# A change to a kernel

A Trainium2 kernel in raw Bass. Each change is traced through the code before it is run; then its result is given, and at the end why.

## The inputs

From the reference program:

~~~python
kernel_name = 'mk_gnn_resnorm_d2_gnn_r32_7e04f8'
~~~

The reference program's inputs, by name, type and shape:

~~~text
x: float32 [3125, 128]
src: int32 [53125]
dst: int32 [53125]
edge_attr_64: float32 [53125, 64]
L0_gnn_Wq: float32 [128, 128]
L0_gnn_bq: float32 [128]
L0_gnn_Wk: float32 [128, 128]
L0_gnn_bk: float32 [128]
L0_gnn_Wv: float32 [128, 128]
L0_gnn_bv: float32 [128]
L0_gnn_Wo: float32 [128, 128]
L0_gnn_bo: float32 [128]
L0_gnn_g1: float32 [128]
L0_gnn_b1: float32 [128]
L0_gnn_g2: float32 [128]
L0_gnn_b2: float32 [128]
L0_gnn_W1: float32 [128, 512]
L0_gnn_bf1: float32 [512]
L0_gnn_W2: float32 [512, 128]
L0_gnn_bf2: float32 [128]
L1_gnn_Wq: float32 [128, 128]
L1_gnn_bq: float32 [128]
L1_gnn_Wk: float32 [128, 128]
L1_gnn_bk: float32 [128]
L1_gnn_Wv: float32 [128, 128]
L1_gnn_bv: float32 [128]
L1_gnn_We: float32 [64, 128]
L1_gnn_Wskip: float32 [128, 128]
L1_gnn_bskip: float32 [128]
L1_gnn_g1: float32 [128]
L1_gnn_b1: float32 [128]
L1_gnn_g2: float32 [128]
L1_gnn_b2: float32 [128]
L1_gnn_Wf1: float32 [128, 512]
L1_gnn_bf1: float32 [512]
L1_gnn_Wf2: float32 [512, 128]
L1_gnn_bf2: float32 [128]
~~~

## The kernel

This version passes the check below. Parts that the changes do not touch are left out, as marked.

~~~python
from contextlib import ExitStack
import concourse.bass as bass
from concourse import mybir
F32 = mybir.dt.float32
BF16 = mybir.dt.bfloat16
I32 = mybir.dt.int32
U32 = mybir.dt.uint32
U8 = mybir.dt.uint8
ACT = mybir.ActivationFunctionType
ALU = mybir.AluOpType
AX = mybir.AxisListType
ENG = mybir.EngineType
ds = bass.ds
P = 128
N = 3125
E = 53125
D = 128
H = 8
C = D // H
FF = 512
ED = 64
NB = 26
NP = NB * P
J = 16
G = 26
T = J * G
EP = T * P
CH = G * P
TK = 4
TP = T // TK
BW = 10 * D
BIG = 3e38
START = 32
EPS = 1e-5
SLOTS = 3
ROW = 2 * (J + 1)
def build(nc, a, out):
    kv_table = nc.dram_tensor("kv_table", (NP, 2 * D), F32, kind="Internal").ap()
    rel_dram = nc.dram_tensor("rel_dram", (G, J * P), BF16, kind="Internal").ap()
    block_dram = nc.dram_tensor("block_dram", (G, J), I32, kind="Internal").ap()
    gate_dram = nc.dram_tensor("gate_dram", (G, ROW), F32, kind="Internal").ap()
    edge_gates = nc.dram_tensor("edge_gates", (J, 4, CH), U8, kind="Internal").ap()
    with ExitStack() as ctx:
        def sb(name, shape, dt=F32):
            return ctx.enter_context(nc.sbuf_tensor(name, shape, dt))
        def sem(name):
            return ctx.enter_context(nc.semaphore(name))
        X = sb("X", [P, NP])
        Y = sb("Y", [P, NP])
        QT = sb("QT", [P, NP + P])
        AGG = sb("AGG", [P, NP + P])
        KV = sb("KV", [P, SLOTS, J, 2 * D])
        OHT = sb("OHT", [P, 2, 2, 8 * P])
        OH = sb("OH", [P, J * P])
        REL = sb("REL", [P, J * P], BF16)
        PR = sb("PR", [P, 2, 512])
        EA = sb("EA", [2 * ED, J // 2 * P])
        GATES = sb("GATES", [P, 4 * CH + 4], U8)
        FIRST, SAMER, LOOP1 = [GATES[:, n * CH:(n + 1) * CH] for n in range(3)]
        SAME = GATES[:, 3 * CH:4 * CH + 4]
        GA = sb("GA", [P, SLOTS, P + 1], BF16)
        GF = sb("GF", [P, SLOTS, P], BF16)
# ... lines 63 to 67 left out
        iota_row = sb("iota_row", [P, P])
# ... lines 69 to 77 left out
        BIAS = sb("BIAS", [3, BW], BF16)
# ... lines 79 to 87 left out
        GB = sb("GB", [P, 4, D])
        MEAN = sb("MEAN", [P, NB])
        RS = sb("RS", [P, NB])
        SD = sb("SD", [P, NB])
        BN = sb("BN", [P, NB, 6])
        TMP = sb("TMP", [P, 768])
        Ls = sb("Ls", [P, P])
        FW = sb("FW", [P, P])
        MX = sb("MX", [P, P])
        DS = sb("DS", [P, P + 1])
        PT = sb("PT", [P, P + 1])
        PM = sb("PM", [P, P])
        SUG = sb("SUG", [P, P + 32])
        SU, gain = SUG[:, 0:P], SUG[:, P + 31:P + 32]
        ZB = sb("ZB", [P, P])
        AL = sb("AL", [P, P])
# ... lines 104 to 111 left out
        RCD = sb("RCD", [P, J])
        RCS = sb("RCS", [P, SLOTS, J])
        PC = sb("PC", [P, 4])
        PS = [ctx.enter_context(nc.psum_tensor(f"PS{b}", [P, 512], F32)) for b in range(8)]
# ... lines 116 to 125 left out
        bias_lo = Y[0:3, 512:960].bitcast(BF16)
        bias_rest = Y[0:3, 960:960 + 896]
        dst_edge = OHT[:, 1, 1, 0:T].bitcast(I32)
        prep = kv_flat[:, 2 * J * 2 * D:3 * J * 2 * D]
        dst_first = prep[:, 0:T].bitcast(I32)
        dstC = prep[0:TP, 512:1026].bitcast(I32)
        srcC = prep[0:TP, 1026:1538].bitcast(I32)
        relC = prep[0:TP, 1538:1794].bitcast(BF16)
        blkC = prep[0:TP, 1794:1798].bitcast(I32)
        firstC, samerC, loopC, sameC = [prep[0:TP, 1798 + n * P:1798 + (n + 1) * P].bitcast(U8) for n in range(4)]
        countC = prep[0:TP, 2310:2822]
        passC = prep[0:TP, 2822:2826]
        seen_rows, pass_rows, own_seen = [prep[0:TP, 2832 + n * 420:2832 + n * 420 + T + 1] for n in range(3)]
        seenC = prep[0:TP, 4092:4096]
        own_tiles = Y[0:TP, 0:T]
        count_rows, same_rows = PS[4][0:TP, 0:T], PS[5][0:TP, 0:T]
        last_dst = Y[0:G, 1900:1916].bitcast(I32)
        prev_dst = Y[0:G, 1916:1932].bitcast(I32)
        same_tile = Y[0:G, 1932:1948]
        gate_rows = Y[0:G, 1948:1948 + ROW]
        tiles = lambda x: x.rearrange("p (k e) -> p k e", k=TK)
        slots = lambda x: x.rearrange("p (h j) -> p h j", j=J + 1)
        max_col, sum_col = max_before[:, 31:32], sum_before[:, 31:32]
        gain_at_d = PS[6][:, P:P + J]
        logits_t, alpha_t = PS[6][:, 0:P], PS[7][:, 0:P]
        S = {n: sem(n) for n in """x_loaded x2_loaded dst_loaded dste_loaded gates_in first_weights weights_loaded
            rel_stored block_loaded gate_stored edges_stored edges_loaded
            rel_loaded gate_loaded out_stored""".split()}
        counts = """we_zeroed consts_made rel_made gate_made prep_step kv_copied kv_free gates_made loops_step seen_step
            pool_go sp_go stat_step moment_step var_ready sd_ready rs_ready
            xn_ready tp_ready ht_ready proj_ready q_made x_kept
            ln_affine ln_last att_ready res_ready hidden_ready gelu_ready ffn_ready ffn_added
            shift_made out_made out2_made bias_made bias_step warmed x_summed x_shifted x_out batch_step
            oht_ready oht2_step oht2_ready qe_ready prod_done e_ready e_used l_ready lt_ready
            fwd_done bwd_done max_turned carry_row max_kept max_back shift_done d_ready exp_ready
            gain_done weight_done sum_done total_done sums_turned zrow_done sums_kept sums_back zin_done z_done inv_done
            alpha_done rc_done rcd_done at_ready rce_ready rcs_ready oh_ready pv_ready agg_ready
            pc_ready act_col count_turned ga_ready
            """.split()
        S.update((n, sem(n)) for n in counts)
        def values(row, at, n, engine, most):
            return nc.values_load_multi_w_load_instructions(row[0:1, ds(at, n)], engines=(engine,), min_val=0, max_val=most,
                                                               skip_runtime_bounds_check_because="they come from dst, which holds indices of nodes")[1]
        def pipelined(eng, *stages, slots=2, unroll=4):
            top = max(ahead for f, ahead in stages)
            def step(n, first, k):
                for f, ahead in stages:
                    if first is None or 0 <= first + ahead < NB:
                        f(n + ahead, (k + ahead) % slots)
            for n in range(-top, 0):
                step(n, n, n)
            trips = (NB - top) // unroll
            with eng.Fori(0, trips) as i:
# ... lines 179 to 182 left out
        def blocks(eng, f, first=0, end=NB, unroll=4):
            trips = (end - first) // unroll
            with eng.Fori(0, trips) as i:
                for k in range(unroll):
                    f(i * unroll + (first + k), (first + k) % 2)
            for n in range(first + unroll * trips, end):
                f(n, n % 2)
        def done(name, n):
            return S[name], n + START
        def rounds(f, eng):
            f(0, 0, soft=False, sums=False)
            f(1, 1, sums=False)
            with eng.Fori(0, 7) as i:
                for k in range(3):
                    f(i * 3 + (2 + k), 2 + k, i)
            f(23, 23)
            f(24, 24)
            f(25, 25, more=False)
            f(26, 26, logits=False, more=False)
            f(27, 27, logits=False, soft=False, more=False)
# ... lines 203 to 209 left out
            def __init__(self, eng, name):
                self.eng, self.s, self.n = eng, S[name], 0
            def run(self, ins):
                ins.then_inc(self.s, 1)
                self.n += 1
                self.eng.wait_ge(self.s, self.n + START)
        block = ctx.enter_context(nc.Block())
        @block.sync
        def _(sp):
# ... lines 219 to 226 left out
            sp.dma_start(dst_edge, a["dst_edge"]).then_inc(S["dste_loaded"], 16)
            sp.dma_start(dst_first, row(a["dst_first"]).broadcast_to([P, T])).then_inc(S["dste_loaded"], 16)
            sp.dma_start(prev_dst, a["dst_ends"][0]).then_inc(S["gates_in"], 16)
            sp.dma_start(last_dst, a["dst_ends"][1]).then_inc(S["gates_in"], 16)
            sp.dma_start(first_row[:, :], row(a["dst_first"])).then_inc(S["block_loaded"], 16)
            sp.wait_ge(*done("rel_made", 2))
            sp.dma_start(flat(rel_dram).rearrange("(p n) -> p n", p=TP), relC).then_inc(S["rel_stored"], 16)
            sp.dma_start(flat(block_dram).rearrange("(p n) -> p n", p=TP), blkC).then_inc(S["rel_stored"], 16)
            sp.wait_ge(*done("gate_made", 3))
            sp.dma_start(gate_dram, gate_rows).then_inc(S["gate_stored"], 16)
            sp.wait_ge(*done("loops_step", 13))
            for n, gate in enumerate((firstC, samerC, loopC, sameC)):
                sp.dma_start(bass.AP(edge_gates.tensor, n * CH, [[P, G], [TK * 4 * CH, J // TK], [4 * CH, TK], [1, P]]),
# ... lines 240 to 246 left out
            for l in range(2):
                def store(n, k):
                    sp.wait_ge(*done("kv_copied", n + (l * NB + 1)))
                    sp.sem_inc(S["sp_go"], 1)
                    sp.dma_start(kv_table[ds(n * P, P), :], kv_out[k]).then_inc(kv_stored[k], 16)
                def stored(n, k):
                    sp.wait_ge(kv_stored[k], n * 4 + (16 - 4 * k + 16 * kv_uses[k] * l))
                    sp.sem_inc(S["kv_free"], 1)
                def indices(n, c, i=0):
                    s, u = c % SLOTS, i + (c // SLOTS + uses[c % SLOTS] * l)
                    if l or c >= SLOTS:
                        sp.wait_ge(gathered[s][1], u * 128)
                    sp.sem_inc(S["sp_go"], 1)
                    sp.dma_start(idx[:, s, :], a["src_batch"][ds(n, 1), :, :].rearrange("a p j -> (a p) j")).then_inc(idx_loaded[s], 16)
                def places(n):
                    sp.wait_ge(*done("oht_ready", n * 2 + 2 * G * l))
                    sp.wait_ge(*done("oht2_ready", n * 2 + 2 * G * l))
                    sp.sem_inc(S["sp_go"], 1)
                    sp.dma_start(REL[:, :], rel_dram[ds(n, 1), :].broadcast_to([P, J * P])).then_inc(S["rel_loaded"], 16)
                def row_gates(n):
                    sp.wait_ge(*done("carry_row", n + G * l))
                    sp.sem_inc(S["sp_go"], 1)
                    sp.dma_start(gates[:, :], gate_dram[ds(n, 1), :].broadcast_to([P, ROW])).then_inc(S["gate_loaded"], 16)
                def features(n, hh):
                    sp.wait_ge(*done("e_ready", n * 4 + (2 * hh - 2)))
                    sp.sem_inc(S["sp_go"], 1)
                    sp.dma_start(EA[:, hh * 4 * P:(hh + 1) * 4 * P], a["edge_batch"][ds(n, 1), :, hh * 4 * P:(hh + 1) * 4 * P]
                                 .rearrange("a p j -> (a p) j")).then_inc(ea_loaded[hh], 16)
# ... lines 275 to 283 left out
                def round(n, c, i=0):
                    if c + 3 < G:
                        indices(n + 3, c + 3, i)
                    if l and c + 1 < G:
                        features(n + 1, 0)
                    if c:
                        row_gates(n)
                    if l and c + 1 < G:
                        features(n + 1, 1)
                    if c + 2 < G:
                        places(n + 2)
# ... lines 295 to 301 left out
            for b0, b1 in ((0, DVE_OUT // 2), (DVE_OUT, (DVE_OUT + full) // 2), (DVE_OUT // 2, DVE_OUT), ((DVE_OUT + full) // 2, full)):
                if b1 <= DVE_OUT:
                    sp.wait_ge(*done("out_made", b1))
                else:
                    sp.wait_ge(*done("out2_made", (NB if b1 == full else b1) - DVE_OUT))
                sp.dma_start(out[b0 * P:b1 * P, :].rearrange("(b p) d -> p b d", p=P),
                             Y[:, b0 * P:b1 * P].rearrange("p (b d) -> p b d", b=b1 - b0)).then_inc(S["out_stored"], 16)
# ... lines 309 to 311 left out
        def _(pool):
            g = nc.gpsimd
            g.memset(We[:, :], 0.0).then_inc(S["we_zeroed"], 1)
            g.memset(ones[:, :], 1.0).then_inc(S["consts_made"], 1)
            g.memset(ones3[:, :], 1.0).then_inc(S["consts_made"], 1)
            g.memset(one_col[:, :], 1.0).then_inc(S["consts_made"], 1)
            g.memset(ident[:, :], 0.0).then_inc(S["consts_made"], 1)
            g.memset(hsel[:, :], 1.0).then_inc(S["consts_made"], 1)
            g.memset(max_row[:, :], 0.0).then_inc(S["consts_made"], 1)
            g.memset(sum_rows[:, :], 0.0).then_inc(S["consts_made"], 1)
            g.memset(SUG[:, :], 0.0).then_inc(S["consts_made"], 1)
            g.memset(QT[:, NP:NP + P], 0.0).then_inc(S["consts_made"], 1)
            g.memset(minus_big[:, :], -BIG).then_inc(S["consts_made"], 1)
            pool.wait_ge(*done("consts_made", 10))
            g.affine_select(out=ident[:, :], in_=ident[:, :], compare_op=ALU.not_equal, fill=1.0,
                            base=0, pattern=[[-1, P]], channel_multiplier=1).then_inc(S["consts_made"], 1)
            by_head = hsel[:, :].rearrange("p (h c) -> p h c", h=H)
            g.affine_select(out=by_head, in_=by_head, compare_op=ALU.is_ge, fill=0.0,
                            base=0, pattern=[[-C, H], [0, C]], channel_multiplier=1).then_inc(S["consts_made"], 1)
            g.iota(iota_row[:, :], pattern=[[1, P]], base=0, channel_multiplier=0,
                   allow_small_or_imprecise_dtypes=True).then_inc(S["consts_made"], 1)
            g.iota(minus_part[:, :], pattern=[[-P, 2]], base=0, channel_multiplier=-1,
                   allow_small_or_imprecise_dtypes=True).then_inc(S["consts_made"], 1)
            g.iota(iota_part[:, :], pattern=[[P, 2]], base=0, channel_multiplier=1,
                   allow_small_or_imprecise_dtypes=True).then_inc(S["consts_made"], 1)
            pool.wait_ge(*done("consts_made", 12))
            g.affine_select(out=by_head, in_=by_head, compare_op=ALU.is_ge, fill=0.0,
                            base=C - 1, pattern=[[C, H], [0, C]], channel_multiplier=-1).then_inc(S["consts_made"], 1)
            g.memset(own_tiles, 1.0).then_inc(S["gates_made"], 1)
            g.memset(SAME[:, CH:CH + 4], 0).then_inc(S["gates_made"], 1)
            by_tile = own_tiles.rearrange("p (q k) -> p q k", k=TK)
            pool.wait_ge(*done("gates_made", 1))
            g.affine_select(out=by_tile, in_=by_tile, compare_op=ALU.is_equal, fill=0.0,
                            base=0, pattern=[[-1, TP], [0, TK]], channel_multiplier=1).then_inc(S["gates_made"], 1)
            g.memset(AGG[:, :], 0.0).then_inc(S["gates_made"], 1)
            pool.wait_ge(S["weights_loaded"], 16 * WEIGHTS)
            for l in range(2):
                if l:
                    def keep(n, k):
                        pool.wait_ge(*done("xn_ready", n + (2 * NB + 1)))
                        pool.sem_inc(S["pool_go"], 1)
                        g.tensor_copy(X[:, ds(n * P, P)], xn[k]).then_inc(S["x_kept"], 1)
# ... lines 354 to 356 left out
                def gather(n, c, i=0):
                    s, u = c % SLOTS, i + (c // SLOTS + 1 + uses[c % SLOTS] * l)
                    pool.wait_ge(idx_loaded[s], u * 16)
                    for hh in range(2):
                        pool.wait_ge(*done("agg_ready", n * 4 + (4 * G * l + 2 * hh + 2 - 4 * SLOTS)))
                        pool.sem_inc(S["pool_go"], 1)
                        for j in range(hh * 8, hh * 8 + 8):
                            g.indirect_dma_start(KV[:, s, j, :], None, kv_table,
                                                 bass.IndirectOffsetOnAxis(ap=idx[:, s, j:j + 1], axis=0)).then_inc(gathered[s][hh], 16)
# ... lines 366 to 370 left out
                if l:
                    x3 = X[:, :].rearrange("p (n d) -> p n d", n=NB)
                    g.tensor_tensor(x3, x3, GB[:, 3, :].unsqueeze(1).broadcast_to([P, NB, D]), ALU.add).then_inc(S["x_shifted"], 1)
                if l == 0:
                    def sum_residuals(n, k):
                        pool.wait_ge(*done("res_ready", n + 1))
                        at = ds(n * P, P)
                        pool.sem_inc(S["pool_go"], 1)
                        g.tensor_tensor(X[:, at], X[:, at], Y[:, at], ALU.add).then_inc(S["x_summed"], 1)
                    blocks(pool, sum_residuals)
                else:
                    def affine(n, k):
                        at = ds(n * P, P)
                        pool.wait_ge(*done("xn_ready", n + (3 * NB + 1)))
                        pool.sem_inc(S["pool_go"], 1)
                        g.tensor_tensor(Y[:, at], Y[:, at], GB[:, 0, :], ALU.mult).then_inc(S["ln_affine"], 1)
                        pool.wait_ge(*done("ln_affine", n * 3 + 1))
                        pool.wait_ge(*done("tp_ready", n + (3 * NB - 1)))
                        pool.sem_inc(S["pool_go"], 1)
                        g.tensor_tensor(hN[k], Y[:, at], GB[:, 1, :], ALU.add).then_inc(S["ln_affine"], 1)
                        pool.wait_ge(*done("ln_affine", n * 3 + 2))
                        pool.sem_inc(S["pool_go"], 1)
                        g.tensor_tensor(Y[:, at], Y[:, at], GB[:, 1, :], ALU.add).then_inc(S["ln_affine"], 1)
                    blocks(pool, affine)
                    def scale_last(n, k):
                        pool.wait_ge(*done("xn_ready", n + (4 * NB + 1)))
                        pool.wait_ge(*done("x_out", n - 1))
                        g.tensor_tensor(hN[k], xn[k], GB[:, 2, :], ALU.mult).then_inc(S["ln_last"], 1)
                    blocks(pool, scale_last)
        @block.scalar
        def _(act):
            sc = nc.scalar
            warmed = Steps(act, "warmed")
            def warm(function):
                warmed.run(sc.activation(cols[0:1, 7:8], ones[0:1, 0:1], function))
            def roots(n):
                warm(ACT.Sqrt)
                act.wait_ge(*done("var_ready", n))
                sc.activation(SD[:, :], RS[:, :], ACT.Sqrt).then_inc(S["sd_ready"], 1)
            def w(dst, src, name="weights_loaded"):
                act.dma_start(dst, src).then_inc(S[name], 16)
# ... lines 412 to 416 left out
            w(Wo[:, :], a["L0_gnn_Wo"])
            act.wait_ge(*done("we_zeroed", 1))
            for b in range(2):
                w(We[b * ED:(b + 1) * ED, b * D:(b + 1) * D], a["L1_gnn_We"])
# ... lines 421 to 424 left out
            w(GB[:, :, :].rearrange("p a d -> p (a d)"), row(a["L1_affine"]).broadcast_to([P, 4 * D]))
            act.wait_ge(*done("consts_made", 16))
            act.wait_ge(S["first_weights"], 16 * FIRST_WEIGHTS)
            for l in range(2):
                if l == 0:
                    roots(1)
                def turned(n, k):
                    act.wait_ge(*done("tp_ready", n + (2 * NB * l + 1)))
                    act.wait_ge(*done("proj_ready", n + (NB * l - 1)))
                    if l == 0:
                        sc.activation(hT[k % 2], PS[k % 2][:, 0:P], ACT.Identity, bias=gb[:, 1:2], scale=gb[:, 0:1]).then_inc(S["ht_ready"], 1)
                    else:
                        sc.activation(hT[k % 2], PS[k % 2][:, 0:P], ACT.Copy).then_inc(S["ht_ready"], 1)
                def keys_values(n, k):
                    act.wait_ge(*done("q_made", n + (NB * l + 1)))
                    act.wait_ge(*done("kv_free", n + (NB * l - 3)))
                    sc.activation(kv_out[k], PS[2 + k % 2][:, D:3 * D], ACT.Copy).then_inc(S["kv_copied"], 1)
                pipelined(act, (turned, 2), (keys_values, 0), slots=4)
                def one_hots(n):
                    act.wait_ge(S["rel_loaded"], n * 16 + (16 * G * l + 16))
                    act.wait_ge(*done("qe_ready", n * 4 + 4 * G * l))
                    for nf in range(2):
                        sc.activation(OHT[:, 1, nf, :], REL[:, 8 * P:16 * P], ACT.Abs, bias=minus_part[:, nf:nf + 1]).then_inc(S["oht2_step"], 1)
                    for nf in range(2):
                        act.wait_ge(*done("oht2_step", n * 2 + (2 * G * l + nf + 1)))
                        sc.activation(OHT[:, 1, nf, :], OHT[:, 1, nf, :], ACT.Relu, bias=one_col[:, 0:1], scale=-1.0).then_inc(S["oht2_ready"], 1)
# ... lines 451 to 469 left out
                def scale_at_d(n, c):
                    act.wait_ge(*done("rce_ready", n + (G * l + 1)))
                    act.wait_ge(*done("act_col", n * (2 * J) + (2 * T * l - 2 * J)))
                    sc.activation(RCS[:, c % SLOTS, :], gain_at_d, ACT.Copy).then_inc(S["rcs_ready"], 1)
                def exponentials(n):
                    act.wait_ge(*done("d_ready", n * 2 + (2 * G * l + 2)))
                    sc.activation(PT[:, :], DS[:, :], ACT.Exp).then_inc(S["exp_ready"], 1)
                def gates_of(n, c):
                    if l == 0 and c == 0:
                        act.wait_ge(S["edges_loaded"], 16 * H)
                    sc.activation(GA[:, c % SLOTS, :], SAME[:, ds(n * P, P + 1)], ACT.Identity, bias=minus_big[:, 0:1], scale=BIG)                        .then_inc(S["ga_ready"], 1)
                    sc.activation(GF[:, c % SLOTS, :], FIRST[:, ds(n * P, P)], ACT.Identity, bias=minus_big[:, 0:1], scale=BIG)                        .then_inc(S["ga_ready"], 1)
# ... lines 482 to 496 left out
                act.wait_ge(S["rel_stored"], 32)
                act.wait_ge(*done("rel_made", 3))
                act.wait_ge(S["block_loaded"], 32)
                warm(ACT.Exp)
                one_hots(0)
                act.wait_ge(*done("gates_made", 4))
                rounds(round, act)
                roots(2 if l == 0 else 4)
                def gelus(n, k):
                    act.wait_ge(*done("hidden_ready", n + (NB * l + 1)))
                    act.wait_ge(*done("ffn_ready", n + (NB * l - 1)))
                    for c in range(4):
                        sc.activation(gT[k][:, c, :], PS[2 + k][:, c * P:(c + 1) * P], ACT.Gelu,
                                      bias=bf1[l][:, c:c + 1]).then_inc(S["gelu_ready"], 1)
# ... lines 511 to 519 left out
            def normalise_last(n, k):
                at, one = ds(n * P, P), ds(n, 1)
                sc.activation(Y[:, at], X[:, at], ACT.Identity, bias=SD[:, one], scale=RS[:, one]).then_inc(S["out2_made"], 1)
            blocks(act, normalise_last, first=DVE_OUT)
        @block.tensor
        def _(pe):
            te = nc.tensor
            for n in counts:
                pe.sem_inc(S[n], START)
            pe.wait_ge(*done("consts_made", 16))
            pe.wait_ge(*done("loops_step", 7))
            ends = tiles(countC)[:, :, P - 1]
            for k in range(TK):
# ... lines 533 to 538 left out
            for l in range(2):
                Wd = (3 + l) * D
                def turn(n, k):
                    pe.wait_ge(*done("xn_ready", n + (2 * NB * l + 1)))
                    pe.wait_ge(*done("ht_ready", n + (2 * NB * l - 1)))
                    te.transpose(PS[k][:, 0:P], xn[k], ident[:, :]).then_inc(S["tp_ready"], 1)
                def project(n, k):
                    pe.wait_ge(*done("ht_ready", n + (2 * NB * l + 1)))
                    pe.wait_ge(*done("kv_copied", n + (NB * l - 1)))
                    te.matmul(PS[2 + k][:, 0:Wd], ones3[:, :], Bp[l], start=True, stop=False)
                    te.matmul(PS[2 + k][:, 0:Wd], hT[k], Wp[l][:, :], start=False, stop=True).then_inc(S["proj_ready"], 1)
                pipelined(pe, (turn, 2), (project, 0))
                pe.wait_ge(S["block_loaded"], 32)
                pe.wait_ge(*done("q_made", NB * (l + 1)))
                pe.wait_ge(*done("kv_copied", NB * (l + 1)))
                pe.wait_ge(S["weights_loaded"], 16 * WEIGHTS)
                blks = [None] * 8
                def queries_of(n, q):
                    if q % 2 == 0:
                        blks[:] = values(block_row, n * J + 4 * q, 8, ENG.PE, NP - P)
                        pe.wait_ge(*done("oht2_ready" if q // 2 else "oht_ready", n * 2 + (2 * G * l + 2)))
                    pe.wait_ge(*done("prod_done", n * 4 + (4 * G * l + q - 1)))
                    for m in range(4):
                        blk = blks[q % 2 * 4 + m]
                        o = PS[q % 2][:, m * P:(m + 1) * P]
                        e0 = ((4 * q + m) % 8) * P
                        te.matmul(o, OHT[:, q // 2, 0, e0:e0 + P], QT[:, ds(blk, P)], start=True, stop=False)
                        last = te.matmul(o, OHT[:, q // 2, 1, e0:e0 + P], QT[:, ds(blk + P, P)], start=False, stop=True)
                    last.then_inc(S["qe_ready"], 1)
                def edge_part(n, q):
                    if q % 2 == 0:
                        pe.wait_ge(ea_loaded[q // 2], n * 16 + 16)
                    pe.wait_ge(*done("e_used", n * 4 + (q - 1)))
                    for m in range(2):
                        e0 = (2 * q + m) * P
                        last = te.matmul(PS[2 + q % 2][:, 2 * m * D:2 * (m + 1) * D], EA[:, e0:e0 + P], We[:, :], start=True, stop=True)
                    last.then_inc(S["e_ready"], 1)
                def turn_logits(n):
                    pe.wait_ge(*done("l_ready", n * 4 + (4 * G * l + 4)))
                    pe.wait_ge(*done("rcs_ready", n + G * l))
                    te.transpose(logits_t, Ls[:, :], ident[:, :]).then_inc(S["lt_ready"], 1)
                def turn_alpha(n):
                    pe.wait_ge(*done("alpha_done", n + (G * l + 1)))
                    te.transpose(alpha_t, AL[:, :], ident[:, :]).then_inc(S["at_ready"], 1)
                def spread_gains(n):
                    pe.wait_ge(*done("rcd_done", n + (G * l + 1)))
                    te.matmul(gain_at_d, hsel[:, :], RCD[:, :], start=True, stop=True).then_inc(S["rce_ready"], 1)
                def add_up(n, c, q):
                    if q == 0:
                        pe.wait_ge(*done("oh_ready", n * 2 + (2 * G * l + 2)))
                    pe.wait_ge(*done("pv_ready", n * 4 + (4 * G * l + q + 1)))
                    pe.wait_ge(*done("act_col", n * (2 * J) + (2 * T * l + 8 * (q - 1))))
                    for m in range(4):
                        j = 4 * q + m
                        last = te.matmul(PS[4 + q % 2][:, m * P:(m + 1) * P], KV[:, c % SLOTS, j, D:2 * D],
                                         OH[:, j * P:(j + 1) * P], start=True, stop=True)
                    last.then_inc(S["agg_ready"], 1)
# ... lines 596 to 632 left out
                for n in range(NB):
                    k = n % 2
                    pe.wait_ge(*done("res_ready", n + (NB * l - 1)))
                    if l == 0:
                        te.matmul(PS[k][:, 0:P], ones3[:, :], bo, start=True, stop=False)
                        te.matmul(PS[k][:, 0:P], AGG[:, n * P:(n + 1) * P], Wo[:, :], start=False, stop=True).then_inc(S["att_ready"], 1)
                    else:
                        te.transpose(PS[k][:, 0:P], AGG[:, n * P:(n + 1) * P], ident[:, :]).then_inc(S["att_ready"], 1)
                pe.wait_ge(*done("res_ready", NB * (l + 1)))
                def turn2(n, k):
                    if l == 0:
                        pe.wait_ge(*done("xn_ready", n + (NB + 1)))
                    else:
                        pe.wait_ge(*done("ln_affine", n * 3 + 2))
                    pe.wait_ge(*done("ht_ready", n + ((2 * l + 1) * NB - 1)))
                    te.transpose(PS[k][:, 0:P], (hN if l else xn)[k], ident[:, :]).then_inc(S["tp_ready"], 1)
                def widen(n, k):
                    pe.wait_ge(*done("ht_ready", n + ((2 * l + 1) * NB + 1)))
                    pe.wait_ge(*done("gelu_ready", n * 4 + (4 * NB * l - 4)))
                    for c in range(4):
                        last = te.matmul(PS[2 + k][:, c * P:(c + 1) * P], W1[l][:, c * P:(c + 1) * P], hT[k], start=True, stop=True)
                    last.then_inc(S["hidden_ready"], 1)
                def narrow(n, k):
                    pe.wait_ge(*done("gelu_ready", n * 4 + (4 * NB * l + 4)))
                    pe.wait_ge(*done("ffn_added", n + (NB * l - 1)))
                    o = PS[4 + k][:, 0:P]
                    te.matmul(o, ones3[:, :], bf2[l], start=True, stop=False)
                    for c in range(4):
                        last = te.matmul(o, gT[k][:, c, :], W2[l][:, c, :], start=False, stop=(c == 3))
                    last.then_inc(S["ffn_ready"], 1)
# ... lines 663 to 665 left out
        def _(dve):
            v = nc.vector
            def scan(o, gate, data, init, op0, op1):
                return v.tensor_tensor_scan(o, gate, data, init, op0, op1)
            def block_stats(src, n):
                v.bn_stats(BN[:, ds(n, 1), :].rearrange("p a c -> p (a c)"), src[:, ds(n * P, P)]).then_inc(S["stat_step"], 1)
# ... lines 672 to 688 left out
            def normalise(o, src, n):
                return v.tensor_scalar(o, src[:, ds(n * P, P)], MEAN[:, ds(n, 1)], RS[:, ds(n, 1)], ALU.subtract, ALU.mult)
            dve.wait_ge(S["dst_loaded"], 32)
            before_edge, edge_dst, after_edge = [tiles(dstC[:, n:n + TK * P]) for n in range(3)]
            v.tensor_scalar(blkC, edge_dst[:, :, 0], 7, 7, ALU.logical_shift_right, ALU.logical_shift_left).then_inc(S["rel_made"], 1)
            v.tensor_tensor(tiles(sameC), edge_dst, before_edge, ALU.is_equal).then_inc(S["loops_step"], 1)
            v.tensor_tensor(tiles(loopC), edge_dst, tiles(srcC), ALU.is_equal).then_inc(S["loops_step"], 1)
            v.tensor_tensor(tiles(firstC), edge_dst, before_edge[:, :, 0:1].broadcast_to([TP, TK, P]), ALU.is_equal).then_inc(S["loops_step"], 1)
            v.tensor_tensor(passC, edge_dst[:, :, P - 1], before_edge[:, :, 0], ALU.is_equal).then_inc(S["loops_step"], 1)
            dve.wait_ge(*done("rel_made", 1))
            v.tensor_tensor(tiles(relC), edge_dst, blkC.unsqueeze(2).broadcast_to([TP, TK, P]), ALU.subtract).then_inc(S["rel_made"], 1)
            dve.wait_ge(*done("loops_step", 4))
            v.memset(tiles(sameC)[:, :, 0:1], 0).then_inc(S["loops_step"], 1)
            v.memset(tiles(samerC)[:, :, 0:1], 0).then_inc(S["loops_step"], 1)
            dve.wait_ge(*done("loops_step", 5))
            scan(countC, sameC, loopC, 0.0, ALU.mult, ALU.add).then_inc(S["loops_step"], 1)
            v.tensor_copy(tiles(samerC)[:, :, 1:P], tiles(sameC)[:, :, 1:P][:, :, ::-1]).then_inc(S["loops_step"], 1)
            dve.wait_ge(S["dste_loaded"], 32)
            v.tensor_tensor(rel_edge[:, :], dst_edge, dst_first[:, :], ALU.subtract).then_inc(S["rel_made"], 1)
            dve.wait_ge(S["gates_in"], 32)
            v.memset(gate_rows, -BIG).then_inc(S["gate_made"], 1)
            v.tensor_tensor(same_tile, last_dst, prev_dst, ALU.is_equal).then_inc(S["gate_made"], 1)
            dve.wait_ge(*done("gate_made", 2))
            v.tensor_scalar(slots(gate_rows)[:, :, 1:J + 1], same_tile.unsqueeze(1).broadcast_to([G, 2, J]), 1.0, BIG,
                            ALU.subtract, ALU.mult).then_inc(S["gate_made"], 1)
            bias = Steps(dve, "bias_step")
            def split_biases(first, end):
                c, w = slice(first * D, end * D), (end - first) * D
                raw, parts = bias_raw[:, c], BIAS[:, c]
                hi, mid, lo, rest = bias_hi[:, 0:w], bias_mid[:, 0:w], bias_lo[:, 0:w], bias_rest[:, 0:w]
                bias.run(v.tensor_copy(hi, raw))
                bias.run(v.tensor_tensor(rest, raw, hi, ALU.subtract))
                bias.run(v.tensor_copy(mid, rest))
                bias.run(v.tensor_tensor(lo, rest, mid, ALU.subtract))
                bias.run(v.tensor_scalar(parts, hi, ident[0:3, 0:1], None, ALU.mult))
                bias.run(v.scalar_tensor_tensor(parts, mid, ident[0:3, 1:2], parts, ALU.mult, ALU.add))
                bias.run(v.scalar_tensor_tensor(parts, lo, ident[0:3, 2:3], parts, ALU.mult, ALU.add))
                dve.sem_inc(S["bias_made"], 1)
            dve.wait_ge(S["first_weights"], 16 * FIRST_WEIGHTS)
            dve.wait_ge(*done("consts_made", 16))
            v.tensor_reduce(dsel[:, :], ident[:, :].rearrange("p (h j) -> p j h", h=H), AX.X, ALU.add).then_inc(S["prep_step"], 1)
            split_biases(0, 3)
            dve.wait_ge(*done("count_turned", 1))
            dve.wait_ge(*done("gates_made", 3))
            v.memset(seen_rows[:, 0:1], 0.0).then_inc(S["loops_step"], 1)
            v.tensor_copy(pass_rows[:, 0:T], same_rows).then_inc(S["loops_step"], 1)
            dve.wait_ge(*done("loops_step", 10))
            scan(seen_rows[:, 1:T + 1], pass_rows[:, 0:T], count_rows, 0.0, ALU.mult, ALU.add).then_inc(S["loops_step"], 1)
            dve.wait_ge(*done("loops_step", 11))
            v.tensor_tensor(own_seen[:, 0:T], seen_rows[:, 0:T], own_tiles, ALU.mult).then_inc(S["seen_step"], 1)
            dve.wait_ge(*done("seen_step", 1))
            v.tensor_reduce(seenC, own_seen[:, 0:T].rearrange("p (q k) -> p k q", k=TK), AX.X, ALU.add).then_inc(S["seen_step"], 1)
            v.scalar_tensor_tensor(loopC, countC, 1.0, loopC, ALU.is_equal, ALU.mult).then_inc(S["loops_step"], 1)
            dve.wait_ge(*done("loops_step", 12))
            dve.wait_ge(*done("seen_step", 2))
            v.tensor_tensor(tiles(countC), tiles(firstC), seenC.unsqueeze(2).broadcast_to([TP, TK, P]), ALU.mult).then_inc(S["seen_step"], 1)
            dve.wait_ge(*done("seen_step", 3))
            v.tensor_tensor(loopC, loopC, countC, ALU.is_gt).then_inc(S["loops_step"], 1)
            dve.wait_ge(S["x_loaded"], 16)
            blocks(dve, lambda n, k: block_stats(X, n), end=NB // 2, unroll=6)
            dve.wait_ge(S["x2_loaded"], 16)
            blocks(dve, lambda n, k: block_stats(X, n), first=NB // 2, unroll=6)
            inv_std(1)
            for l in range(2):
                def normal(n, k):
                    dve.wait_ge(*done("tp_ready", n + (2 * NB * l - 1)))
                    if l:
                        dve.wait_ge(*done("x_kept", n - 1))
                    normalise(xn[k], X, n).then_inc(S["xn_ready"], 1)
                def queries(n, k):
                    at = ds(n * P, P)
                    dve.wait_ge(*done("proj_ready", n + (NB * l + 1)))
                    if l:
                        dve.wait_ge(*done("x_kept", n + 1))
                        v.tensor_tensor(Y[:, at], PS[2 + k][:, 3 * D:4 * D], X[:, at], ALU.add).then_inc(S["batch_step"], 1)
                    v.tensor_scalar(QT[:, at], PS[2 + k][:, 0:D], 0.25, None, ALU.mult).then_inc(S["q_made"], 1)
                def one_hots1(n):
                    dve.wait_ge(S["rel_loaded"], n * 16 + (16 * G * l + 16))
                    dve.wait_ge(*done("qe_ready", n * 4 + (4 * G * l - 2)))
                    for nf in range(2):
                        yield v.tensor_scalar(OHT[:, 0, nf, :], REL[:, 0:8 * P], iota_part[:, nf:nf + 1], None,
                                              ALU.is_equal).then_inc(S["oht_ready"], 1)
                def add_edges(n, c, i, q):
                    s, u = c % SLOTS, i + (c // SLOTS + 1 + uses[c % SLOTS] * l)
                    if q % 2 == 0:
                        dve.wait_ge(gathered[s][q // 2], u * 128)
                    if l:
                        dve.wait_ge(*done("e_ready", n * 4 + (q + 1)))
                        kv = KV[:, s, 4 * q:4 * q + 4, :].rearrange("p j (t d) -> p j t d", t=2)
                        ep = PS[2 + q % 2][:, :].rearrange("p (j d) -> p j d", j=4).unsqueeze(2).broadcast_to([P, 4, 2, D])
                        v.tensor_tensor(kv, kv, ep, ALU.add).then_inc(S["e_used"], 1)
                def products(n, c, q):
                    if l:
                        dve.wait_ge(*done("e_used", n * 4 + (q + 1)))
                    dve.wait_ge(*done("qe_ready", n * 4 + (4 * G * l + q + 1)))
                    dve.wait_ge(*done("l_ready", n * 4 + (4 * G * l + q - 1)))
                    v.tensor_tensor(PR[:, q % 2, :].rearrange("p (j d) -> p j d", j=4), KV[:, c % SLOTS, 4 * q:4 * q + 4, 0:D],
                                    PS[q % 2][:, :].rearrange("p (j d) -> p j d", j=4), ALU.mult).then_inc(S["prod_done"], 1)
                def add_products(n, q):
                    dve.wait_ge(*done("prod_done", n * 4 + (4 * G * l + q + 1)))
                    if q == 0:
                        dve.wait_ge(*done("lt_ready", n + G * l))
                    v.tensor_reduce(Ls[:, :].rearrange("p (h j) -> p j h", h=H)[:, 4 * q:4 * q + 4, :],
                                    PR[:, q % 2, :].rearrange("p (j h c) -> p j h c", j=4, h=H), AX.X, ALU.add).then_inc(S["l_ready"], 1)
                of = lambda x, n: x[:, ds(n * P, P)]
                def forward_max(n, c):
                    dve.wait_ge(*done("lt_ready", n + (G * l + 1)))
                    dve.wait_ge(*done("ga_ready", n * 2 + (2 * G * l + 2)))
                    scan(FW[:, :], GA[:, c % SLOTS, 0:P], logits_t, -BIG, ALU.add, ALU.max).then_inc(S["fwd_done"], 1)
                def backward_max(n, c):
                    dve.wait_ge(*done("fwd_done", n + (G * l + 1)))
                    scan(MX[:, ::-1], GA[:, c % SLOTS, 1:P + 1][:, ::-1], FW[:, ::-1], -BIG, ALU.add, ALU.max).then_inc(S["bwd_done"], 1)
                by_slot = lambda x: slots(x)[:, :, 1:J + 1]
                earlier = lambda x: slots(x)[:, :, 0:J]
                def turn_max(n):
                    dve.wait_ge(*done("fwd_done", n + (G * l + 1)))
                    dve.wait_ge(*done("max_kept", n + G * l))
                    v.transpose(by_slot(max_row[:, :]), FW[:, P - 32:P]).then_inc(S["max_turned"], 1)
                def carry_max(n):
                    dve.wait_ge(S["gate_loaded"], n * 16 + (16 * G * l + 16))
                    dve.wait_ge(*done("max_turned", n + (G * l + 1)))
                    scan(mrow[:, :], gates[:, :], max_row[:, :], 0.0, ALU.add, ALU.max).then_inc(S["carry_row"], 1)
                def max_back(n):
                    dve.wait_ge(*done("carry_row", n + (G * l + 1)))
                    v.transpose(max_before[:, :], earlier(mrow[:, :])).then_inc(S["max_back"], 1)
                    v.tensor_copy(slots(max_row[:, :])[:, :, 0], slots(mrow[:, :])[:, :, J]).then_inc(S["max_kept"], 1)
                def shifts(n, c):
                    dve.wait_ge(*done("max_back", n + (G * l + 1)))
                    dve.wait_ge(*done("bwd_done", n + (G * l + 1)))
                    v.scalar_tensor_tensor(MX[:, :], GF[:, c % SLOTS, :], max_col, MX[:, :], ALU.add, ALU.max).then_inc(S["shift_done"], 1)
                    dve.wait_ge(*done("shift_done", n + (G * l + 1)))
                    v.tensor_tensor(DS[:, 0:P], logits_t, MX[:, :], ALU.subtract).then_inc(S["d_ready"], 1)
                    v.tensor_scalar(DS[:, P:P + 1], max_col, MX[:, 0:1], 0.0, ALU.subtract, ALU.min).then_inc(S["d_ready"], 1)
                p_of = PT if l else PM
                def segment_sums(n):
                    dve.wait_ge(*done("exp_ready", n + (G * l + 1)))
                    if l == 0:
                        v.scalar_tensor_tensor(PM[:, :], of(LOOP1, n), 1.0, PT[:, 0:P], ALU.add, ALU.mult).then_inc(S["weight_done"], 1)
                    v.tensor_tensor(gain, PT[:, P:P + 1], FIRST[:, ds(n * P + (P - 1), 1)], ALU.mult).then_inc(S["gain_done"], 1)
                    if l == 0:
                        dve.wait_ge(*done("weight_done", n + 1))
                    scan(SU, of(SAME, n), p_of[:, 0:P], 0.0, ALU.mult, ALU.add).then_inc(S["sum_done"], 1)
                def totals(n):
                    dve.wait_ge(*done("sum_done", n + (G * l + 1)))
                    scan(ZB[:, ::-1], of(SAMER, n), SUG[:, P - 1::-1], 0.0, ALU.mult, ALU.max).then_inc(S["total_done"], 1)
                def turn_sums(n):
                    dve.wait_ge(*done("sum_done", n + (G * l + 1)))
                    dve.wait_ge(*done("gain_done", n + (G * l + 1)))
                    dve.wait_ge(*done("sums_kept", n + G * l))
                    v.transpose(by_slot(sum_rows[:, :]), SUG[:, P - 32:P + 32]).then_inc(S["sums_turned"], 1)
                def carry_sum(n):
                    dve.wait_ge(*done("sums_turned", n + (G * l + 1)))
                    scan(zrow[:, :], sum_rows[:, ROW:2 * ROW], sum_rows[:, 0:ROW], 0.0, ALU.mult, ALU.add).then_inc(S["zrow_done"], 1)
                def sums_back(n):
                    dve.wait_ge(*done("zrow_done", n + (G * l + 1)))
                    v.transpose(sum_before[:, :], earlier(zrow[:, :])).then_inc(S["sums_back"], 1)
                    v.tensor_copy(slots(sum_rows[:, 0:ROW])[:, :, 0], slots(zrow[:, :])[:, :, J]).then_inc(S["sums_kept"], 1)
                def alphas(n):
                    dve.wait_ge(*done("sums_back", n + (G * l + 1)))
                    v.tensor_tensor(cols[:, 2:3], sum_col, PT[:, P:P + 1], ALU.mult).then_inc(S["zin_done"], 1)
                    dve.wait_ge(*done("zin_done", n + (G * l + 1)))
                    dve.wait_ge(*done("total_done", n + (G * l + 1)))
                    v.scalar_tensor_tensor(ZB[:, :], of(FIRST, n), cols[:, 2:3], ZB[:, :], ALU.mult, ALU.add).then_inc(S["z_done"], 1)
                    dve.wait_ge(*done("z_done", n + (G * l + 1)))
                    v.reciprocal(ZB[:, :], ZB[:, :]).then_inc(S["inv_done"], 1)
                    dve.wait_ge(*done("inv_done", n + (G * l + 1)))
                    v.tensor_tensor(AL[:, :], p_of[:, 0:P], ZB[:, :], ALU.mult).then_inc(S["alpha_done"], 1)
                    v.scalar_tensor_tensor(cols[:, 3:4], FIRST[:, ds(n * P, 1)], cols[:, 2:3], ZB[:, 0:1], ALU.mult, ALU.mult).then_inc(S["rc_done"], 1)
                def gains(n):
                    dve.wait_ge(*done("rc_done", n + (G * l + 1)))
                    dve.wait_ge(*done("rce_ready", n + G * l))
                    v.tensor_scalar(RCD[:, :], dsel[:, :], cols[:, 3:4], None, ALU.mult).then_inc(S["rcd_done"], 1)
                def windows(n, hh):
                    if hh == 0:
                        dve.wait_ge(*done("agg_ready", n * 4 + 4 * G * l))
                    v.tensor_tensor(OH[:, hh * 8 * P:(hh + 1) * 8 * P].rearrange("p (m n) -> p m n", m=8),
                                    iota_row[:, :].unsqueeze(1).broadcast_to([P, 8, P]),
                                    rel_edge[:, ds(n * J + 8 * hh, 8)].unsqueeze(2).broadcast_to([P, 8, P]),
                                    ALU.is_equal).then_inc(S["oh_ready"], 1)
                def weigh(n, c, q):
                    if q == 0:
                        dve.wait_ge(*done("at_ready", n + (G * l + 1)))
                    v4 = KV[:, c % SLOTS, 4 * q:4 * q + 4, D:2 * D].rearrange("p m (h c) -> p m h c", h=H)
                    at = alpha_t.rearrange("p (h j) -> p j h", h=H)[:, 4 * q:4 * q + 4, :].unsqueeze(3).broadcast_to([P, 4, H, C])
                    v.tensor_tensor(v4, v4, at, ALU.mult).then_inc(S["pv_ready"], 1)
                def round(n, c, i=0, logits=True, soft=True, sums=True, more=True):
                    if logits:
                        add_edges(n, c, i, 0)
                    if soft:
                        forward_max(n - 1, c - 1)
                    if logits:
                        products(n, c, 0)
                    if soft:
                        turn_max(n - 1)
                        backward_max(n - 1, c - 1)
                        carry_max(n - 1)
                    if logits:
                        add_edges(n, c, i, 1)
                        add_products(n, 0)
                    if soft:
                        max_back(n - 1)
# ... lines 890 to 906 left out
                    if logits:
                        add_products(n, 2)
                    if soft:
                        carry_sum(n - 1)
                    if logits:
                        add_edges(n, c, i, 3)
                        products(n, c, 3)
                    if soft:
                        sums_back(n - 1)
                        windows(n - 1, 0)
                        alphas(n - 1)
                        gains(n - 1)
                        windows(n - 1, 1)
                    if logits:
                        add_products(n, 3)
                    if soft:
                        for q in range(4):
                            weigh(n - 1, c - 1, q)
                pipelined(dve, (normal, 3), (queries, 0))
                if l:
                    dve.wait_ge(*done("batch_step", NB))
                    dve.wait_ge(*done("x_kept", NB))
                if l == 0:
                    split_biases(3, 10)
                dve.wait_ge(S["rel_stored"], 32)
                for ins in one_hots1(0):
                    pass
                rounds(round, dve)
                def residual(n, k):
                    at = ds(n * P, P)
                    dve.wait_ge(*done("att_ready", n + (NB * l + 1)))
                    v.tensor_tensor(Y[:, at], PS[k][:, 0:P], (Y if l else X)[:, at], ALU.add).then_inc(S["res_ready"], 1)
                def residual_stats(n, k):
                    dve.wait_ge(*done("res_ready", n + (NB * l + 1)))
                    block_stats(Y, n)
                pipelined(dve, (residual, 1), (residual_stats, 0))
                inv_std(2 if l == 0 else 4)
                def normal2(n, k):
                    if l == 0:
                        dve.wait_ge(*done("tp_ready", n + (NB - 1)))
                        normalise(xn[k], Y, n).then_inc(S["xn_ready"], 1)
                    else:
                        normalise(Y[:, ds(n * P, P)], Y, n).then_inc(S["xn_ready"], 1)
                def turned2(n, k):
                    dve.wait_ge(*done("tp_ready", n + ((2 * l + 1) * NB + 1)))
                    dve.wait_ge(*done("hidden_ready", n + (NB * l - 1)))
                    if l == 0:
                        v.tensor_scalar(hT[k], PS[k][:, 0:P], gb[:, 2:3], gb[:, 3:4], ALU.mult, ALU.add).then_inc(S["ht_ready"], 1)
                    else:
                        v.tensor_copy(hT[k], PS[k][:, 0:P]).then_inc(S["ht_ready"], 1)
                def add_ffn(n, k):
                    at = ds(n * P, P)
                    dve.wait_ge(*done("ffn_ready", n + (NB * l + 1)))
                    if l == 0:
                        dve.wait_ge(*done("x_summed", n + 1))
                        v.tensor_tensor(X[:, at], PS[4 + k][:, 0:P], X[:, at], ALU.add).then_inc(S["ffn_added"], 1)
                    else:
                        dve.wait_ge(*done("ln_affine", n * 3 + 3))
                        v.tensor_tensor(Y[:, at], PS[4 + k][:, 0:P], Y[:, at], ALU.add).then_inc(S["ffn_added"], 1)
                def ffn_stats(n, k):
                    dve.wait_ge(*done("ffn_added", n + (NB * l + 1)))
                    block_stats(Y if l else X, n)
# ... lines 969 to 971 left out
            def normal3(n, k):
                dve.wait_ge(*done("ln_last", n - 1))
                normalise(xn[k], Y, n).then_inc(S["xn_ready"], 1)
            def add_input(n, k):
                at = ds(n * P, P)
                dve.wait_ge(*done("ln_last", n + 1))
                v.tensor_tensor(X[:, at], X[:, at], hN[k], ALU.add).then_inc(S["x_out"], 1)
            def out_stats(n, k):
                dve.wait_ge(*done("x_out", n + 1))
                block_stats(X, n)
# ... lines 982 to 985 left out
DVE_OUT = 14
FIRST_WEIGHTS = 3
WEIGHTS = 11
_SHAPED = ["L0_gnn_Wo", "L0_gnn_W1", "L0_gnn_W2", "L1_gnn_We", "L1_gnn_Wf1", "L1_gnn_Wf2"]
_BIASES = ["L0_gnn_bq", "L0_gnn_bk", "L0_gnn_bv", "L1_gnn_bq", "L1_gnn_bk", "L1_gnn_bv", "L1_gnn_bskip", "L0_gnn_bo",
           "L0_gnn_bf2", "L1_gnn_bf2"]
_AFFINE = ("g1", "b1", "g2", "b2")
def kernel(**inputs):
# ... lines 994 to 1027 left out
    for name, v in arrays.items():
        dt = U32 if name == "src_batch" else mybir.dt.from_np(v.dtype)
        a[name] = nc.dram_tensor(f"in_{name}", v.shape, dt, kind="ExternalInput").ap()
    out = nc.dram_tensor("out_0", (N, D), F32, kind="ExternalOutput").ap()
# ... lines 1032 to 1035 left out
~~~

## The check

Each version is built for the chip and then run in the instruction-level simulator with its race detector on. The run must end, and the outputs must be finite and agree with the reference within bounds. A version can fail by a data race, a semaphore race, a deadlock, NaN or inf, wrong values, a read of memory that it has not written, or a refusal by the build. The simulator fills memory that was never written with NaN and refuses most reads of bytes that still belong to an earlier tile.

## Change 1, to the kernel above

~~~diff
--- before.py
+++ after.py
@@ -147,11 +147,12 @@
         slots = lambda x: x.rearrange("p (h j) -> p h j", j=J + 1)
         max_col, sum_col = max_before[:, 31:32], sum_before[:, 31:32]
         gain_at_d = PS[6][:, P:P + J]
+        iota_psum = PS[7][:, P:2 * P]
         logits_t, alpha_t = PS[6][:, 0:P], PS[7][:, 0:P]
         S = {n: sem(n) for n in """x_loaded x2_loaded dst_loaded dste_loaded gates_in first_weights weights_loaded
             rel_stored block_loaded gate_stored edges_stored edges_loaded
             rel_loaded gate_loaded out_stored""".split()}
-        counts = """we_zeroed consts_made rel_made gate_made prep_step kv_copied kv_free gates_made loops_step seen_step
+        counts = """we_zeroed consts_made rel_made gate_made prep_step kv_copied kv_free gates_made loops_step seen_step iota_kept
             pool_go sp_go stat_step moment_step var_ready sd_ready rs_ready
             xn_ready tp_ready ht_ready proj_ready q_made x_kept
             ln_affine ln_last att_ready res_ready hidden_ready gelu_ready ffn_ready ffn_added
@@ -726,6 +727,7 @@
                 dve.sem_inc(S["bias_made"], 1)
             dve.wait_ge(S["first_weights"], 16 * FIRST_WEIGHTS)
             dve.wait_ge(*done("consts_made", 16))
+            v.tensor_copy(iota_psum, iota_row[:, :]).then_inc(S["iota_kept"], 1)
             v.tensor_reduce(dsel[:, :], ident[:, :].rearrange("p (h j) -> p j h", h=H), AX.X, ALU.add).then_inc(S["prep_step"], 1)
             split_biases(0, 3)
             dve.wait_ge(*done("count_turned", 1))
@@ -860,9 +862,10 @@
                     v.tensor_scalar(RCD[:, :], dsel[:, :], cols[:, 3:4], None, ALU.mult).then_inc(S["rcd_done"], 1)
                 def windows(n, hh):
                     if hh == 0:
+                        dve.wait_ge(*done("iota_kept", 1))
                         dve.wait_ge(*done("agg_ready", n * 4 + 4 * G * l))
                     v.tensor_tensor(OH[:, hh * 8 * P:(hh + 1) * 8 * P].rearrange("p (m n) -> p m n", m=8),
-                                    iota_row[:, :].unsqueeze(1).broadcast_to([P, 8, P]),
+                                    iota_psum.unsqueeze(1).broadcast_to([P, 8, P]),
                                     rel_edge[:, ds(n * J + 8 * hh, 8)].unsqueeze(2).broadcast_to([P, 8, P]),
                                     ALU.is_equal).then_inc(S["oh_ready"], 1)
                 def weigh(n, c, q):
~~~

### Trace

1. Hunks, in order.
 - Hunk 1 adds the view `iota_psum = PS[7][:, P:2 * P]`: bank 7, bytes 512 to 1023 per partition, all four quadrants.
 - Hunk 1 also adds the counter name `iota_kept` to `counts`.
 - Hunk 2 adds a VectorE copy of `iota_row` into `iota_psum`, incrementing `iota_kept`.
 - Hunk 3 makes `windows` wait on `iota_kept` and read `iota_psum` in place of `iota_row`.

2. The new counter. `for n in counts: pe.sem_inc(S[n], START)` raises it by 32, and the copy adds 1. `done("iota_kept", 1)` is 33, reached only with both. The copy runs once, so 33 holds through both layers. One more semaphore joins roughly a hundred, under the 256 on the core, of which some are reserved. Closed by the `pe.sem_inc` line.

3. The copy. `iota_row` is written by GpSimd's `g.iota(iota_row...)`, one of 16 `consts_made` increments. The copy stands after `dve.wait_ge(*done("consts_made", 16))`, that is 48, so its source is complete. The output is fp32 at a 4-byte-aligned address, so VectorE may write it. Nothing printed uses bank 7 that early: the counting rows are in `PS[4]` and `PS[5]`.

4. Operands of `windows`. The inputs are `iota_psum` in PSUM and `rel_edge` in SBUF. One PSUM tensor input is allowed; the broadcast has step 0 in a later dimension, with partitions still from dimension 0. The output `OH` is in SBUF. It is legal.

5. Do the values survive? The other printed user of bank 7 is `alpha_t = PS[7][:, 0:P]`, written by `te.transpose(alpha_t, AL[:, :], ident[:, :])` and read in `weigh`. The transpose writes fp32 columns 0 to 127; the iota occupies 128 to 255. A clearing of `has_written` leaves data alone. Printed projections, FFN and attention outputs use banks 0 to 5. `inv_std` is left out, so its buffers are not judged. On printed lines the iota stays intact, so wrong values do not follow from overwriting.

6. Bytes are disjoint, but is the bank free? The Trainium skill's PSUM page says a TensorE write and a VectorE read in one bank and quadrant at the same time collide even at disjoint columns, and must be guarded by bank. Both accesses here cover all partitions of bank 7, so their order must be found.

7. VectorE order in one round with `soft`: `windows(n - 1, 0)`, `alphas(n - 1)`, `gains(n - 1)`, `windows(n - 1, 1)`, then optional `add_products(n, 3)`, then `weigh`. The first half precedes `alphas`, whose `AL` write increments `alpha_done`. An earlier transpose, for block n-2, is finished because that block's `weigh` waited on `at_ready`. So `windows(n - 1, 0)` is separated from transposes on both sides.

8. The second half. TensorE's `turn_alpha(n - 1)` waits on `alpha_done` only, raised in `alphas`, before `windows(n - 1, 1)` is issued. VectorE meanwhile runs `gains` and then that half, reading bank 7 for 8*128 = 1024 elements per partition. Its next wait on the transpose is `at_ready` in `weigh`, after the read. Nothing in these lines orders the read against the transpose.

9. Could another TensorE wait hold the transpose back? TensorE's `round` is left out, so its order is not guessed. A preceding `turn_logits(n)` would wait on `l_ready` from `add_products(n, 3)`, which follows the window half. Round 26 has `logits=False`, though: no such product exists. There, for block 25, `spread_gains` waits on `rcd_done`, raised before `windows(25, 1)`. The printed wait that covers the second window half is `oh_ready` in `add_up`. `add_up(25)` also needs `pv_ready`, hence `weigh(25)`, hence `at_ready` from `turn_alpha(25)`; it cannot stand before that transpose. So even a favourable order of middle rounds leaves block 25 open, in layer 0 already.

10. First and middle trips. In round 1, `windows(0, 1)` meets `turn_alpha(0)` after `alpha_done` reaches 33; in round 13, `windows(12, 1)` meets `turn_alpha(12)` at 45. Whether these overlap depends on the omitted TensorE order; block 25 does not need it.

11. Hang and uninitialised data. `windows` gains only a satisfied wait, so no cycle arises. The copy precedes every `windows` on the VectorE queue and is awaited through 33, so no NaN is read.

12. Weighing. Legality, counters, initialisation and data survival close. What remains is VectorE's read of `iota_psum` in the second window half against TensorE's transpose into `alpha_t`, same bank and quadrants, with no ordering wait on the printed lines. The forecast is a PSUM bank conflict, reported as a data race. The residual doubt is an unseen wait in TensorE's `round`.

Verdict before the run: it fails with a data race (chance of passing: 6 in 100).

### Result

The version failed with a data race.

~~~text
PsumBankConflict: PSUM bank conflict (core 0): DVE READ(PS7) and the earlier PE WRITE(PS7) both use PSUM bank 7, partitions 0-31, and nothing orders them: the earlier instruction is PE instruction #160 and engine DVE is only synchronized with PE instructions through #151.
Prior Instruction I-8115 :  PE Matmult wait:S[alpha_done]>=33 out=[dt.float32@PS7_set:[[512, 128], [1, 128]]] in=[dt.float32@ident_set:[[128, 128], [1, 128]], dt.float32@AL_set:[[128, 128], [1, 128]]] start_tensor_calc=True stop_tensor_calc=True is_transpose=True tile_size=(128, 128) tile_position=(0, 0)  update:S[at_ready]++1
Current Instruction I-13385 : DVE TensorTensor out=[dt.float32@OH_set+1024:[[2048, 128], [1, 1024]]] in=[dt.float32@PS7_set+128:[[512, 128], [0, 8], [1, 128]], dt.float32@rel_edge_set+8:[[416, 128], [1, 8], [0, 128]]] op=AluOpType.is_equal  update:S[oh_ready]++1
~~~

## Trying a fix

Step 8 found this fault. The prior instruction, with `alpha_done` at 33, is the transpose of block 0; the DVE read at `rel_edge` offset 8, `OH` offset 1024, is `windows(0, 1)`. Step 10's first trip therefore overlaps. The repair tried here holds `turn_alpha` until both window halves have finished.

~~~diff
--- before.py
+++ after.py
@@ -581,4 +581,5 @@
                 def turn_alpha(n):
                     pe.wait_ge(*done("alpha_done", n + (G * l + 1)))
+                    pe.wait_ge(*done("oh_ready", n * 2 + (2 * G * l + 2)))
                     te.transpose(alpha_t, AL[:, :], ident[:, :]).then_inc(S["at_ready"], 1)
                 def spread_gains(n):
~~~

Both halves of block n raise `oh_ready` to the awaited count, so the transpose follows their reads; the next block's halves follow `weigh`, which waits on `at_ready`. The new risk is a deadlock: `gains` stands before the second half and waits for the previous block's `spread_gains`, which likely precedes this transpose in TensorE's omitted `round`. The awaited window halves need nothing from this transpose. An omitted use of bank 7 is the smaller doubt. Chance of passing: 88 in 100.

The patched version passed the check.

The run confirms the wait on `oh_ready`, not run on a chip, and bears out the forecast's guess that the left-out `round` places `spread_gains` without a deadlock. It cures the fault and gives up the overlap of `turn_alpha` with `gains` and the second window half. "Step 10's first trip therefore overlaps" goes too far: the message shows missing order, not overlap in time.

## Why change 1 failed

The rule that decides is on the Trainium skill's PSUM page: two engines are kept apart by bank × quadrant, not by address. Before the change `windows` read `iota_row` in SBUF, and the printed VectorE read of bank 7, in `weigh`, came after `at_ready`. The change adds a VectorE read of bank 7 in `windows(n - 1, 1)`, between `alpha_done` and the wait on `at_ready`, and nothing orders it against `turn_alpha(n - 1)`.

On a chip. The page reports `PSUM_COLLISION`, status 1004 and wrong reads when the two overlap in time. Actual overlap on a chip: not run.

The trace in hindsight. The forecast was right. Steps 7 and 8 decided it, and both hold. Step 9 argued block 25 from printed waits, since TensorE's `round` is left out. Step 10 left block 0 open; the message settles that it is already unordered there, so the first failure comes earlier than the block the trace leaned on. Step 12's doubt about an unseen wait is settled for block 0. Block 25 was never reported on its own; the patched version, whose new wait covers each block, passed.

To carry over. When a constant operand moves from SBUF into spare columns of a PSUM bank, list every access, read or write, that another engine makes to the same bank and quadrant, and find what orders each one against the new accesses; disjoint columns do not help.
